# A change to a kernel

A Trainium2 kernel in raw Bass for eight cores. Each change is traced through the code before it is run; then its result is given, and at the end why.

## The inputs

From the reference program:

~~~python
kernel_name = 'mk_seq_postln_d1_jaxref_2048_fbcebd'
def setup_inputs(seed: int = 0):
    np.random.seed(seed)
    _w = jnp.asarray
    def _L0_attn_setup():
        import jax, jax.numpy as jnp
        import numpy as np
        D_MODEL = 2048
        N_HEADS = 16
        HEAD_DIM = D_MODEL // N_HEADS
        NEG_BIG = -1e+30
        key = jax.random.key(seed)
        ks = jax.random.split(key, 9)
        B, T = (2, 2048)
        s_in = 1.0 / np.sqrt(D_MODEL)
        s_hd = 1.0 / np.sqrt(D_MODEL)
        return {'q_input': jax.random.normal(ks[0], (B, T, D_MODEL), dtype=jnp.float32), 'Wq': jax.random.normal(ks[1], (D_MODEL, D_MODEL), dtype=jnp.float32) * s_in, 'bq': jnp.zeros((D_MODEL,), dtype=jnp.float32), 'Wk': jax.random.normal(ks[2], (HEAD_DIM, D_MODEL), dtype=jnp.float32) * s_in, 'bk': jnp.zeros((HEAD_DIM,), dtype=jnp.float32), 'Wv': jax.random.normal(ks[3], (HEAD_DIM, D_MODEL), dtype=jnp.float32) * s_in, 'bv': jnp.zeros((HEAD_DIM,), dtype=jnp.float32), 'Wo': jax.random.normal(ks[4], (D_MODEL, D_MODEL), dtype=jnp.float32) * s_hd, 'bo': jnp.zeros((D_MODEL,), dtype=jnp.float32)}
    _L0_attn_in = _L0_attn_setup()
    def _L0_ffn_setup():
        import jax, jax.numpy as jnp
        import numpy as np
        B, S, D, H = (4, 2048, 2048, 8192)
        def fwht(x):
            orig_shape = x.shape
            n = orig_shape[-1]
            x = x.reshape(-1, n)
            h = 1
            while h < n:
                xb = x.reshape(-1, n // (2 * h), 2, h)
                a = xb[:, :, 0, :]
                b = xb[:, :, 1, :]
                x = jnp.stack([a + b, a - b], axis=2).reshape(-1, n)
                h *= 2
            scale = jnp.asarray(1.0 / np.sqrt(n), dtype=x.dtype)
            return (x * scale).reshape(orig_shape)
        key = jax.random.key(seed)
        kx, k1, k2, k3 = jax.random.split(key, 4)
        x = jax.random.normal(kx, (B, S, D), dtype=jnp.float32)
        W1 = jax.random.normal(k1, (H, D), dtype=jnp.float32) * (1.0 / np.sqrt(D))
        W2 = jax.random.normal(k2, (D, H), dtype=jnp.float32) * (1.0 / np.sqrt(H))
        W3 = jax.random.normal(k3, (H, D), dtype=jnp.float32) * (1.0 / np.sqrt(D))
        return {'x': x, 'W1': W1, 'W2': W2, 'W3': W3}
    _L0_ffn_in = _L0_ffn_setup()
    _d = {
        "L0_attn_q_input": _L0_attn_in["q_input"],
        "L0_attn_Wq": _L0_attn_in["Wq"],
        "L0_attn_bq": _L0_attn_in["bq"],
        "L0_attn_Wk": _L0_attn_in["Wk"],
        "L0_attn_bk": _L0_attn_in["bk"],
        "L0_attn_Wv": _L0_attn_in["Wv"],
        "L0_attn_bv": _L0_attn_in["bv"],
        "L0_attn_Wo": _L0_attn_in["Wo"],
        "L0_attn_bo": _L0_attn_in["bo"],
        "L0_ffn_W1": _L0_ffn_in["W1"],
        "L0_ffn_W2": _L0_ffn_in["W2"],
        "L0_ffn_W3": _L0_ffn_in["W3"],
    }
    _x0 = _d["L0_attn_q_input"]
    _d["L0_attn_q_input"] = jax.random.normal(jax.random.fold_in(jax.random.key(seed), 1), (2, 4096, 2048), dtype=_x0.dtype)
    del _x0
    return _d
~~~

## The kernel

This version passes the check below. Parts that the changes do not touch are left out, as marked.

~~~python
import contextlib
import numpy as np
import ml_dtypes
import concourse.bass as bass
import concourse.mybir as mybir
from concourse.bass_utils import run_bass_kernel_spmd
F32 = mybir.dt.float32
BF16 = mybir.dt.bfloat16
U8 = mybir.dt.uint8
AF = mybir.ActivationFunctionType
AX = mybir.AxisListType
B, T, D, HN, HD, HF = 2, 4096, 2048, 16, 128, 8192
DC = D // 128
J = 8
NG = 4
SC = float(1.0 / np.sqrt(128.0))
FW = float(1.0 / np.sqrt(8192.0))
NEG = -1.0e30
EPS_LN = 1.0e-5
def build_program():
    nc = bass.Bass("TRN2", target_bir_lowering=False)
    XBT = nc.dram_tensor("XBT", [D, T], BF16, kind="ExternalInput")
    XTOWN = nc.dram_tensor("XTOWN", [128, DC * 1024], BF16, kind="ExternalInput")
    XOWN = nc.dram_tensor("XOWN", [1024, D], F32, kind="ExternalInput")
    WQS = nc.dram_tensor("WQS", [4, 128, 16 * 512], BF16, kind="ExternalInput")
    WKS = nc.dram_tensor("WKS", [128, DC * 128], BF16, kind="ExternalInput")
    WVS = nc.dram_tensor("WVS", [128, DC * 128], BF16, kind="ExternalInput")
    WOS = nc.dram_tensor("WOS", [4, 128, 16 * 512], BF16, kind="ExternalInput")
    W1S = nc.dram_tensor("W1S", [64, 128, DC * 128], BF16, kind="ExternalInput")
    W3S = nc.dram_tensor("W3S", [64, 128, DC * 128], BF16, kind="ExternalInput")
    W2T = nc.dram_tensor("W2T", [HF, D], BF16, kind="ExternalInput")
    BQC = nc.dram_tensor("BQC", [128, 16], F32, kind="ExternalInput")
    BKC = nc.dram_tensor("BKC", [128, 1], F32, kind="ExternalInput")
    BVC = nc.dram_tensor("BVC", [128, 1], F32, kind="ExternalInput")
    BOR = nc.dram_tensor("BOR", [1, D], F32, kind="ExternalInput")
    CONSTI = nc.dram_tensor("CONSTI", [128, 448], BF16, kind="ExternalInput")
    MASKI = nc.dram_tensor("MASKI", [128, 2048], F32, kind="ExternalInput")
    EPSI = nc.dram_tensor("EPSI", [128, 2], F32, kind="ExternalInput")
    OUT = nc.dram_tensor("OUT", [J, 128, D], F32, kind="ExternalOutput")
    W2P = nc.dram_tensor("W2P", [2, 64, 128, 1024], BF16)
    X1S = nc.dram_tensor("X1S", [J, 128, D], F32)
    stack = contextlib.ExitStack()
    with stack:
        ent = stack.enter_context
        def sem(name):
            return ent(nc.semaphore(name))
        GA = ent(nc.sbuf_tensor("GA", [128, 196608], U8))
        CB = ent(nc.sbuf_tensor("CB", [128, 448], BF16))
        BQ = ent(nc.sbuf_tensor("BQ", [128, 16], F32))
        BK = ent(nc.sbuf_tensor("BK", [128, 1], F32))
        BV = ent(nc.sbuf_tensor("BV", [128, 1], F32))
        BO2 = ent(nc.sbuf_tensor("BO2", [1, 2 * D], BF16))
        RR = ent(nc.sbuf_tensor("RR", [1, 1024], F32))
        RB2 = ent(nc.sbuf_tensor("RB2", [1, 1024], BF16))
        LNS = ent(nc.sbuf_tensor("LNS", [128, 64], F32))
        EPSB = ent(nc.sbuf_tensor("EPSB", [128, 2], F32))
        pb = [ent(nc.psum_tensor("pb%d" % i, [128, 512], F32)) for i in range(8)]
        dCB = sem("dCB")
        dMask = sem("dMask")
        dBQ = sem("dBQ")
        dEPS = sem("dEPS")
        dBK = sem("dBK")
        dBV = sem("dBV")
# ... lines 64 to 80 left out
        tK = sem("tK")
        tV = sem("tV")
        tVT = sem("tVT")
        tP0 = sem("tP0")
        tQ = sem("tQ")
        tQK = sem("tQK")
        tRS = sem("tRS")
        tRB = sem("tRB")
        tO = sem("tO")
        tXT = sem("tXT")
        tG = sem("tG")
        tL = sem("tL")
        tH = sem("tH")
        tDtau = sem("tDtau")
        tDend = sem("tDend")
        vBOd = sem("vBOd")
        vBOc = sem("vBOc")
        vP0 = sem("vP0")
        vMask = sem("vMask")
        vPair = sem("vPair")
        vRS = sem("vRS")
        vRec = sem("vRec")
        vAT = sem("vAT")
        vO = sem("vO")
        vBN = sem("vBN")
        vAggr = sem("vAggr")
        vMR = sem("vMR")
        vNB = sem("vNB")
        vXC = sem("vXC")
# ... lines 110 to 115 left out
        sQ = sem("sQ")
        sE = sem("sE")
        sLn = sem("sLn")
        sRs = sem("sRs")
# ... lines 120 to 123 left out
        sHid = sem("sHid")
        block = ent(nc.Block())
        GB = GA.bitcast(BF16)
        GF = GA.bitcast(F32)
        def vb(off, n):
            return GB[:, off // 2: off // 2 + n]
        def vf(off, n):
            return GF[:, off // 4: off // 4 + n]
        O_R = 0
        O_XTB = 0
        O_WQ = 0
        O_HID = 0
        O_KT = 65536
        O_VP = 73728
        O_MASK = 81920
        O_PB = 90112
        O_RECB = 98304
        O_VT = 102400
        O_P0 = 104448
        O_S1 = 104448
        O_KSQ = 120832
        O_B = 131072
        O_C = 163840
        R = vf(O_R, J * D)
        kT = vb(O_KT, 4096)
        vP = vb(O_VP, 4096)
        maskP = vf(O_MASK, 2048)
        pbuf = [vb(O_PB + i * 1024, 512) for i in range(8)]
        recB = [vf(O_RECB + i * 2048, 512) for i in range(2)]
        vTs = [vb(O_VT + i * 1024, 512) for i in range(2)]
        qT = vb(O_B, DC * 1024)
        woB = [vb(O_B + i * 16384, 8192) for i in range(2)]
        x1T = vb(O_B, DC * 1024)
        S1g = vf(O_B, 4 * D)
        xTown = vb(O_C, DC * 1024)
        attnT = vb(O_C, DC * 1024)
        hid = vb(O_HID, 64 * 1024)
        S1 = [vf(O_S1 + i * 8192, 2048) for i in range(2)]
        p0_wi = [vb(O_P0 + k * 4096, 2048) for k in range(2)]
        p0_st = [vb(O_P0 + 8192 + k * 4096, 2048) for k in range(2)]
        wkB = vb(O_B, 2048)
        wvB = vb(O_B + 4096, 2048)
        xtb = [vb(O_XTB + i * 16384, 8192) for i in range(2)]
        wqb = [vb(O_WQ + i * 16384, 8192) for i in range(2)]
        x1tm = [vb(O_KSQ + i * 4096, 2048) for i in range(2)]
        w1b = [vb(O_C + i * 4096, 2048) for i in range(2)]
        w3b = [vb(O_C + 8192 + i * 4096, 2048) for i in range(2)]
        silu = [vf(O_C + 16384 + i * 4096, 1024) for i in range(2)]
        hbuf = [vb(O_C + 24576 + i * 2048, 1024) for i in range(2)]
        NW2 = 4
        w2pb = [vb(O_C + i * 2048, 1024) for i in range(NW2)]
        x1rl = [vf(O_C + 8192 + i * 4096, 1024) for i in range(2)]
        outst = [vf(O_C + 16384 + i * 8192, 2048) for i in range(2)]
        IDN = CB[:, 0:128]
        H128 = CB[:, 128:256]
        H64 = CB[0:64, 256:320]
        H64B = CB[64:128, 256:320]
        ONEC = CB[:, 320:321]
        ONER = CB[0:1, 320:448]
        NU = J * NG
        NP0 = 64
        P0U = 16
        def n_exp(k, g):
            return NG * 4 * (k * (k + 1) // 2) + g * 4 * (k + 1)
        N_EXP = n_exp(J, 0)
        E_SW = n_exp(P0U // NG, P0U % NG)
        def score_bank(n):
            return (0, 1)[n % 2] if n < E_SW else (0, 1, 6, 7)[(n - E_SW) % 4]
        def tensor(e):
            def mm(out, lhsT, rhs, start, stop, tp=None):
                if tp is None:
                    return e.matmul(out, lhsT, rhs, start=start, stop=stop,
                                    skip_group_check=True)
                return e.matmul(out, lhsT, rhs, start=start, stop=stop,
                                skip_group_check=True, tile_position=tp)
            def p0_step(j):
                if j >= NP0:
                    return
                wi = p0_wi[j % 2]
                e.wait_ge(dP0in[j % 2], 32 * (j // 2 + 1))
                for q4 in range(4):
                    ps = pb[6 + q4 % 2]
                    if q4 < 2:
                        if j > 0:
                            e.wait_ge(vP0 if j % 2 == 0 else sP0, 4 * ((j - 1) // 2) + q4 + 3)
                    else:
                        e.wait_ge(sP0 if j % 2 == 0 else vP0, 4 * (j // 2) + q4 - 1)
                    mm(ps[0:64, :], H64, wi[0:64, q4 * 512:q4 * 512 + 512], True, True, tp=(0, 0))
                    mm(ps[64:128, :], H64B, wi[64:128, q4 * 512:q4 * 512 + 512], True, True,
                       tp=(64, 64)).then_inc(tP0, 1)
            j0 = 0
            e.wait_ge(dCB, 16)
            e.wait_ge(dWK, 16)
            e.wait_ge(dWV, 16)
            for blk in range(8):
# ... lines 219 to 232 left out
                for st in range(4):
                    sig = blk * 4 + st
                    if sig >= 2:
                        e.wait_ge(sVT, sig - 1)
                    mm(pb[4 + st % 2][:, 0:128], vTs[sl][:, st * 128:st * 128 + 128], IDN,
                       True, True).then_inc(tVT, 1)
                p0_step(j0)
                p0_step(j0 + 1)
# ... lines 241 to 244 left out
            for oq in range(4):
                sl = oq % 2
                e.wait_ge(dWQ[sl], 16 * (oq // 2 + 1))
                for ot in range(4):
# ... lines 249 to 252 left out
                    for c in range(DC):
                        for th in range(2):
                            m = mm(pb[bset + th][:],
                                   wqb[sl][:, c * 512 + ot * 128:c * 512 + ot * 128 + 128],
                                   xTown[:, c * 1024 + th * 512:c * 1024 + th * 512 + 512],
                                   c == 0, c == DC - 1)
                    m.then_inc(tQ, 1)
                    p0_step(j0)
                    j0 += 1
            qT3 = qT.rearrange("p (h x) -> p h x", x=1024)
            e.wait_ge(sVT, 32)
            e.wait_ge(sQ, 32)
            n = 0
            pair = 0
            def rb(u):
                e.wait_ge(vRS, 4 * u + 2)
                if u > 0:
                    e.wait_ge(vRec, u)
                mm(pb[5][:], ONER, RB2[0:1, 0:512], True, False)
                e.wait_ge(vRS, 4 * u + 4)
                mm(pb[5][:], ONER, RB2[0:1, 512:1024], False, True).then_inc(tRB, 1)
            for k in range(J):
                for g in range(NG):
                    u = k * NG + g
                    ntile = 4 * (k + 1)
                    n0 = n_exp(k, g)
                    def av(it):
                        nn = n0 + it
                        if it == 0 and u >= 2:
                            e.wait_ge(vAT, u - 1)
                        e.wait_ge(sE, nn + 1)
                        mm(pb[2 + g % 2][:], vP[:, it * 128:it * 128 + 128], pbuf[nn % 6],
                           it == 0, it == ntile - 1)
                        if it % 2 == 1:
                            p = nn // 2
                            e.wait_ge(vPair, p + 1)
                            if it == 1 and u > 0:
                                e.wait_ge(vRS, 4 * (u - 1) + 1)
                            mm(pb[4][0:1, :], ONEC, pbuf[6 + p % 2], it == 1,
                               it == ntile - 1).then_inc(tRS, 1)
                    for it in range(ntile):
                        nn = n0 + it
                        if nn < E_SW:
                            if nn >= 2:
                                e.wait_ge(sE, nn - 1)
                        elif nn - E_SW in (2, 3):
                            e.wait_ge(vP0, 4 * NP0 // 2)
                        elif nn - E_SW < 2:
                            e.wait_ge(sE, nn - 1)
                        else:
                            e.wait_ge(sE, nn - 3)
                        mm(pb[score_bank(nn)][:], kT[:, it * 128:it * 128 + 128],
                           qT3[:, 4 * g:4 * g + 4, k * 128:k * 128 + 128],
                           True, True).then_inc(tQK, 1)
                        if it == 2 and u > 0:
                            rb(u - 1)
                        if it >= 2:
                            av(it - 2)
                    av(ntile - 2)
                    av(ntile - 1)
                    p0_step(j0)
                    p0_step(j0 + 1)
                    j0 += 2
            rb(NU - 1)
            e.wait_ge(vAT, NU)
            e.wait_ge(vBOc, 4)
            for oc in range(4):
                sl = oc % 2
                e.wait_ge(dWO[sl], 16 * (oc // 2 + 1))
                for k in range(J):
                    c = oc * J + k
                    po = pb[k % 6]
                    if k >= 6:
                        e.wait_ge(vO, c - 5)
                    elif oc > 0:
                        e.wait_ge(vO, (oc - 1) * J + (k + 6 if k < 2 else k) + 1)
                    for h in range(HN):
                        mm(po[:], attnT[:, h * 1024 + k * 128:h * 1024 + k * 128 + 128],
                           woB[sl][:, h * 512:h * 512 + 512], h == 0, False)
                    mm(po[:], ONER, BO2[0:1, oc * 512:oc * 512 + 512], False, False)
                    mm(po[:], ONER, BO2[0:1, 2048 + oc * 512:2048 + oc * 512 + 512],
                       False, True).then_inc(tO, 1)
            for k in range(J):
                for c4 in range(4):
# ... lines 337 to 350 left out
                    m.then_inc(tXT, 1)
            def h128(tau):
                sl = tau % 2
                for th in range(2):
                    e.wait_ge(vHM, 2 * tau + th + 1)
                    mm(pb[4 * sl + th][:], H128, hbuf[sl][:, th * 512:th * 512 + 512],
                       True, True).then_inc(tH, 1)
            e.wait_ge(sXT, 4 * J)
            for tau in range(64):
# ... lines 360 to 385 left out
            for tg in range(2):
                for dh in range(2):
                    ps_ = 2 * tg + dh
                    for tau in range(64):
                        t = ps_ * 64 + tau
                        e.wait_ge(dW2[t % NW2], 16 * (t // NW2 + 1))
                        for tt in range(4):
# ... lines 393 to 400 left out
                            if tau == 63:
                                m.then_inc(tDend, 1)
                            elif tt == 3:
                                m.then_inc(tDtau, 1)
        def vector(e):
            def p0_step(j):
                if j >= NP0 or j % 2 == 0:
                    return
                for q4 in range(4):
                    e.wait_ge(tP0, 4 * j + q4 + 1)
                    if q4 == 0 and j >= 2:
                        e.wait_ge(dP0out[1], 32 * (j // 2))
                    e.tensor_copy(p0_st[1][:, q4 * 512:q4 * 512 + 512],
                                  pb[6 + q4 % 2][:]).then_inc(vP0, 1)
            e.wait_ge(dBOh, 16)
            for cc in range(4):
                sl = slice(cc * 512, cc * 512 + 512)
                e.wait_ge(dBOr, 16 * (cc + 1))
                if cc > 0:
                    e.wait_ge(vBOc, cc)
                e.tensor_sub(RR[0:1, 512:1024], RR[0:1, 0:512], BO2[0:1, sl]).then_inc(vBOd, 1)
                e.wait_ge(vBOd, cc + 1)
                e.tensor_copy(BO2[0:1, 2048 + cc * 512:2048 + cc * 512 + 512],
                              RR[0:1, 512:1024]).then_inc(vBOc, 1)
            j0 = 0
            for _ in range(16 + 16):
                p0_step(j0)
                j0 += 1
            attn4 = attnT.rearrange("p (h x) -> p h x", x=1024)
            def fin(u):
                k, g = u // NG, u % NG
                e.wait_ge(tRB, u + 1)
                if u >= 2:
                    e.wait_ge(vAT, u - 1)
                e.reciprocal(recB[u % 2], pb[5][:]).then_inc(vRec, 1)
                e.wait_ge(vRec, u + 1)
                if u == 0:
                    e.wait_ge(tQ, 16)
                e.tensor_mul(attn4[:, 4 * g:4 * g + 4, k * 128:k * 128 + 128],
                             pb[2 + g % 2][:], recB[u % 2]).then_inc(vAT, 1)
            e.wait_ge(dMask, 16)
            e.wait_ge(vBOc, 4)
            for k in range(J):
                for g in range(NG):
                    u = k * NG + g
                    ntile = 4 * (k + 1)
                    n0 = n_exp(k, g)
                    def pair_of(it):
                        p = (n0 + it) // 2
                        e.wait_ge(sE, n0 + it + 1)
                        if p >= 2:
                            e.wait_ge(tRS, p - 1)
                        e.tensor_add(pbuf[6 + p % 2], pbuf[(n0 + it - 1) % 6],
                                     pbuf[(n0 + it) % 6]).then_inc(vPair, 1)
                    for it in range(ntile):
                        if it >= 4 * k:
                            q4 = it - 4 * k
                            e.wait_ge(tQK, n0 + it + 1)
                            b = score_bank(n0 + it)
                            e.tensor_add(pb[b][:], pb[b][:],
                                         maskP[:, q4 * 512:q4 * 512 + 512]).then_inc(vMask, 1)
                        if it == 2 and u > 0:
                            fin(u - 1)
                        if it >= 2 and (it - 2) % 2 == 1:
                            pair_of(it - 2)
                    pair_of(ntile - 1)
                    e.wait_ge(tRS, n_exp(k, g) // 2 + ntile // 2)
                    e.tensor_scalar_add(RR[0:1, 0:512], pb[4][0:1, :], 1e-30).then_inc(vRS, 1)
                    e.wait_ge(vRS, 4 * u + 1)
                    if u > 0:
                        e.wait_ge(tRB, u)
                    e.tensor_copy(RB2[0:1, 0:512], RR[0:1, 0:512]).then_inc(vRS, 1)
                    e.wait_ge(vRS, 4 * u + 2)
                    e.tensor_sub(RR[0:1, 512:1024], RR[0:1, 0:512], RB2[0:1, 0:512]).then_inc(vRS, 1)
                    e.wait_ge(vRS, 4 * u + 3)
                    e.tensor_copy(RB2[0:1, 512:1024], RR[0:1, 512:1024]).then_inc(vRS, 1)
                    p0_step(j0)
                    p0_step(j0 + 1)
                    j0 += 2
            fin(NU - 1)
            e.wait_ge(dR, 16)
            for oc in range(4):
                for k in range(J):
                    e.wait_ge(tO, oc * J + k + 1)
                    e.tensor_add(R[:, k * 2048 + oc * 512:k * 2048 + oc * 512 + 512],
                                 pb[k % 6][:],
                                 R[:, k * 2048 + oc * 512:k * 2048 + oc * 512 + 512]).then_inc(vO, 1)
            def stats(x, i):
                st = LNS[:, (i % 2) * 32:(i % 2) * 32 + 32]
                for cc in range(4):
                    e.bn_stats(st[:, cc * 6:cc * 6 + 6],
                               x[:, cc * 512:cc * 512 + 512]).then_inc(vBN, 1)
                e.wait_ge(vBN, 4 * i + 4)
                e.bn_aggr(st[:, 24:26], st[:, 0:24]).then_inc(vAggr, 1)
                e.wait_ge(sRs, i + 1)
                e.tensor_mul(st[:, 28:29], st[:, 24:25], st[:, 27:28]).then_inc(vMR, 1)
                e.wait_ge(vMR, i + 1)
                e.tensor_scalar_mul(st[:, 29:30], st[:, 28:29], -1.0).then_inc(vNB, 1)
# ... lines 499 to 534 left out
        def scalar(e):
            def p0_step(j):
                if j >= NP0 or j % 2 == 1:
                    return
                for q4 in range(4):
                    e.wait_ge(tP0, 4 * j + q4 + 1)
                    if q4 == 0 and j >= 2:
                        e.wait_ge(dP0out[0], 32 * (j // 2))
                    e.copy(p0_st[0][:, q4 * 512:q4 * 512 + 512],
                           pb[6 + q4 % 2][:]).then_inc(sP0, 1)
            j0 = 0
            e.wait_ge(dBK, 16)
            e.wait_ge(dBV, 16)
            for blk in range(8):
                sl = blk % 2
                e.wait_ge(tK, blk + 1)
                e.activation(kT[:, blk * 512:blk * 512 + 512], pb[sl][:], AF.Identity,
                             bias=BK[:]).then_inc(sK, 1)
                e.wait_ge(tV, blk + 1)
                if blk >= 2:
                    e.wait_ge(tVT, 4 * (blk - 1))
                e.activation(vTs[sl], pb[2 + sl][:], AF.Identity, bias=BV[:]).then_inc(sV, 1)
                for st in range(4):
                    sig = blk * 4 + st
                    e.wait_ge(tVT, sig + 1)
                    e.copy(vP[:, sig * 128:sig * 128 + 128],
                           pb[4 + st % 2][:, 0:128]).then_inc(sVT, 1)
                p0_step(j0)
                p0_step(j0 + 1)
                j0 += 2
            e.wait_ge(dBQ, 16)
            for h in range(HN):
                bset = 0 if h % 2 == 0 else 2
                e.wait_ge(tQ, h + 1)
                for th in range(2):
                    e.activation(qT[:, h * 1024 + th * 512:h * 1024 + th * 512 + 512],
                                 pb[bset + th][:], AF.Identity, bias=BQ[:, h:h + 1]).then_inc(sQ, 1)
                p0_step(j0)
                j0 += 1
            nmask = 0
            for k in range(J):
                for g in range(NG):
                    ntile = 4 * (k + 1)
                    n0 = n_exp(k, g)
                    for it in range(ntile):
                        nn = n0 + it
                        if it >= 4 * k:
                            nmask += 1
                            e.wait_ge(vMask, nmask)
                        else:
                            e.wait_ge(tQK, nn + 1)
                        if nn >= 6:
                            e.wait_ge(tRS, nn // 2 - 2)
                        e.activation(pbuf[nn % 6], pb[score_bank(nn)][:], AF.Exp,
                                     scale=SC).then_inc(sE, 1)
                    p0_step(j0)
                    p0_step(j0 + 1)
                    j0 += 2
            def rstd(i):
                st = LNS[:, (i % 2) * 32:(i % 2) * 32 + 32]
                e.wait_ge(vAggr, i + 1)
                e.activation(st[:, 26:27], st[:, 25:26], AF.Ln, bias=EPSB[:, 1:2]).then_inc(sLn, 1)
                e.wait_ge(sLn, i + 1)
                e.activation(st[:, 27:28], st[:, 26:27], AF.Exp, scale=-0.5).then_inc(sRs, 1)
                e.wait_ge(sRs, i + 1)
                e.wait_ge(vNB, i + 1)
                return st
            e.wait_ge(dEPS, 16)
            e.wait_ge(tO, 4 * J)
            e.wait_ge(dP0out[0], 32 * 32)
            e.wait_ge(dP0out[1], 32 * 32)
            for k in range(J):
# ... lines 607 to 614 left out
                if k >= 2:
                    e.wait_ge(tXT, 4 * (k - 1))
                e.copy(x1tm[k % 2][:, 0:1024], S1[k % 2][:, 0:1024]).then_inc(sXC, 1)
                for c4 in range(4):
                    e.wait_ge(tXT, 4 * k + c4 + 1)
                    dst = x1T.rearrange("p (c x) -> p c x", x=1024)[
                        :, c4 * 4:c4 * 4 + 4, k * 128:k * 128 + 128]
                    e.copy(dst, pb[4 + c4 % 2][:].rearrange("p (c x) -> p c x", x=128)).then_inc(sXT, 1)
            def hid_out(tau):
                sl = tau % 2
                for th in range(2):
                    e.wait_ge(tH, 2 * tau + th + 1)
                    e.activation(hid[:, tau * 1024 + th * 512:tau * 1024 + th * 512 + 512],
                                 pb[4 * sl + th][:], AF.Identity, scale=FW).then_inc(sHid, 1)
# ... lines 629 to 641 left out
            for tg in range(2):
                for tt in range(4):
# ... lines 644 to 648 left out
                    e.activation(outst[m % 2], S1g[:, tt * 2048:tt * 2048 + 2048], AF.Identity,
                                 bias=st[:, 29:30], scale=st[:, 27:28]).then_inc(sNM, 1)
        def gpsimd(e):
            srcs = W2T.rearrange("(a i) d -> i a d", i=128)
            def p0_step(j):
                if j >= NP0:
                    return
                wi = p0_wi[j % 2]
                if j >= 2:
                    e.wait_ge(tP0, 4 * (j - 1))
                e.dma_start(wi[0:64, :], srcs[2 * j]).then_inc(dP0in[j % 2], 16)
                e.dma_start(wi[64:128, :], srcs[2 * j + 1]).then_inc(dP0in[j % 2], 16)
# ... lines 661 to 684 left out
            for u in range(NU):
                p0_step(j0)
                p0_step(j0 + 1)
                j0 += 2
            e.wait_ge(vAT, NU)
            for oc in range(4):
                sl = oc % 2
# ... lines 692 to 719 left out
            for i in range(2):
                e.wait_ge(dOUT[i], 64)
        def sync(e):
            dsts = W2P.rearrange("a t i d -> i t a d", i=128)
            def p0_step(j):
                if j >= NP0:
                    return
                stb = p0_st[j % 2]
                sA = stb[0:64, :].rearrange("p (a d) -> p a d", a=2)
                sB = stb[64:128, :].rearrange("p (a d) -> p a d", a=2)
                e.wait_ge(sP0 if j % 2 == 0 else vP0, 4 * (j // 2) + 4)
                e.dma_start(dsts[2 * j], sA).then_inc(dP0out[j % 2], 16)
                e.dma_start(dsts[2 * j + 1], sB).then_inc(dP0out[j % 2], 16)
            e.dma_start(CB[:], CONSTI[:]).then_inc(dCB, 16)
            e.dma_start(maskP, MASKI[:]).then_inc(dMask, 16)
            e.dma_start(BQ[:], BQC[:]).then_inc(dBQ, 16)
            e.dma_start(EPSB[:], EPSI[:]).then_inc(dEPS, 16)
            e.dma_start(BK[:], BKC[:]).then_inc(dBK, 16)
            e.dma_start(BV[:], BVC[:]).then_inc(dBV, 16)
            for cc in range(4):
                if cc > 0:
                    e.wait_ge(vBOd, cc)
                e.dma_start(RR[0:1, 0:512], BOR[0:1, cc * 512:cc * 512 + 512]).then_inc(dBOr, 16)
            for j in range(32):
                p0_step(j)
# ... lines 745 to 773 left out
def _host_inputs(inputs):
# ... lines 775 to 787 left out
    C = np.ascontiguousarray
    bfc = ml_dtypes.bfloat16
    WQS = C(Wq.reshape(4, 512, 16, 128).transpose(0, 3, 2, 1)).reshape(4, 128, 16 * 512).astype(bfc)
    WOS = C(Wo.reshape(4, 512, 16, 128).transpose(0, 3, 2, 1)).reshape(4, 128, 16 * 512).astype(bfc)
    WKS = C(Wk.reshape(128, 16, 128).transpose(2, 1, 0)).reshape(128, 16 * 128).astype(bfc)
    WVS = C(Wv.reshape(128, 16, 128).transpose(2, 1, 0)).reshape(128, 16 * 128).astype(bfc)
    W1S = C(W1.reshape(64, 128, 16, 128).transpose(0, 3, 2, 1)).reshape(64, 128, 2048).astype(bfc)
    W3S = C(W3.reshape(64, 128, 16, 128).transpose(0, 3, 2, 1)).reshape(64, 128, 2048).astype(bfc)
    W2Tc = C(W2.T).astype(bfc)
    BQCa = C(bq.reshape(16, 128).T)
    BKCa = C(bk.reshape(128, 1))
    BVCa = C(bv.reshape(128, 1))
    BORa = C(bo.reshape(1, D))
    bf = ml_dtypes.bfloat16
    CONST = np.zeros((128, 448), dtype=bf)
    CONST[:, 0:128] = np.eye(128, dtype=bf)
    def hadamard(n):
        M = np.array([[1.0]], dtype=np.float32)
        while M.shape[0] < n:
            M = np.block([[M, M], [M, -M]])
        return M
    CONST[:, 128:256] = hadamard(128).astype(bf)
    CONST[0:64, 256:320] = hadamard(64).astype(bf)
    CONST[64:128, 256:320] = hadamard(64).astype(bf)
    CONST[:, 320:448] = np.ones((128, 128), dtype=bf)
    EPSIv = np.zeros((128, 2), dtype=f32)
    EPSIv[:, 0] = 1e-30
    EPSIv[:, 1] = EPS_LN
    in_maps = []
    for core in range(8):
        b, r = core // 4, core % 4
        xb = x[b]
        xbT = C(xb.T).astype(bfc)
        xown = C(xb.reshape(32, 128, D)[r::4].reshape(1024, D))
        xTown = C(xown.reshape(8, 128, 16, 128).transpose(3, 2, 0, 1)).reshape(128, 16 * 1024).astype(bfc)
        sp = np.arange(128)[:, None]
        tp = np.arange(128)[None, :]
        maskP = np.zeros((128, 2048), dtype=f32)
        for q in range(4):
            m = np.where(q * 128 + sp >= r * 128 + tp, NEG, 0.0).astype(f32)
            maskP[:, q * 512:(q + 1) * 512] = np.tile(m, (1, 4))
        in_maps.append({
            "XBT": xbT, "XTOWN": xTown, "XOWN": xown,
            "WQS": WQS, "WKS": WKS, "WVS": WVS, "WOS": WOS,
            "W1S": W1S, "W3S": W3S, "W2T": W2Tc,
            "BQC": BQCa, "BKC": BKCa, "BVC": BVCa, "BOR": BORa,
            "CONSTI": CONST, "MASKI": maskP,
            "EPSI": EPSIv,
        })
    return in_maps
def kernel(**inputs):
    in_maps = _host_inputs(inputs)
    nc = build_program()
    res = run_bass_kernel_spmd(nc, in_maps, core_ids=list(range(8)))
    out = np.empty((B, T, D), dtype=np.float32)
    for core in range(8):
        b, r = core // 4, core % 4
        o = np.asarray(res.results[core]["OUT"])
        for j in range(J):
            t0 = (4 * j + r) * 128
            out[b, t0:t0 + 128, :] = o[j]
    return out
~~~

## The check

Each version is built for the chip and then run in the instruction-level simulator with its race detector on. The run must end, and the outputs must be finite and agree with the reference within bounds. A version can fail by a data race, a semaphore race, a deadlock, NaN or inf, wrong values, a read of memory that it has not written, or a refusal by the build. The simulator fills memory that was never written with NaN and refuses most reads of bytes that still belong to an earlier tile. The race detector takes semaphore waits and drains, with what follows from them, as order. Queue order serves between TensorE's matmuls and transposes, except in the row-tile case below; on another engine it does not order a compute instruction's write after an earlier compute instruction's read, whatever the distance. It also counts as data races, when nothing orders them, two engines on one PSUM bank and 32-partition quadrant, reads included; two matmuls from different row tiles of one tiling mode into one bank and quadrant; and two Pool instructions in which different Q7 cores both read or both write the same 16 partitions, the cores being counted from each operand's start partition. A wait on an engine's compute instruction covers its earlier compute instructions. Most reads of SBUF or PSUM bytes last written under another tensor's name are refused, padding included.

## Change 1, to the kernel above

~~~diff
--- before.py
+++ after.py
@@ -34,7 +34,7 @@
     BVC = nc.dram_tensor("BVC", [128, 1], F32, kind="ExternalInput")
     BOR = nc.dram_tensor("BOR", [1, D], F32, kind="ExternalInput")
     CONSTI = nc.dram_tensor("CONSTI", [128, 448], BF16, kind="ExternalInput")
-    MASKI = nc.dram_tensor("MASKI", [128, 2048], F32, kind="ExternalInput")
+    MASKI = nc.dram_tensor("MASKI", [128, 128], F32, kind="ExternalInput")
     EPSI = nc.dram_tensor("EPSI", [128, 2], F32, kind="ExternalInput")
     OUT = nc.dram_tensor("OUT", [J, 128, D], F32, kind="ExternalOutput")
     W2P = nc.dram_tensor("W2P", [2, 64, 128, 1024], BF16)
@@ -51,10 +51,11 @@
         BV = ent(nc.sbuf_tensor("BV", [128, 1], F32))
         BO2 = ent(nc.sbuf_tensor("BO2", [1, 2 * D], BF16))
         RR = ent(nc.sbuf_tensor("RR", [1, 1024], F32))
-        RB2 = ent(nc.sbuf_tensor("RB2", [1, 1024], BF16))
+        RS = ent(nc.sbuf_tensor("RS", [128, 16], F32))
         LNS = ent(nc.sbuf_tensor("LNS", [128, 64], F32))
         EPSB = ent(nc.sbuf_tensor("EPSB", [128, 2], F32))
-        pb = [ent(nc.psum_tensor("pb%d" % i, [128, 512], F32)) for i in range(8)]
+        PS = ent(nc.psum_tensor("PS", [128, 4096], F32))
+        pb = [PS[:, i * 512:i * 512 + 512] for i in range(8)]
         dCB = sem("dCB")
         dMask = sem("dMask")
         dBQ = sem("dBQ")
@@ -84,8 +85,8 @@
         tP0 = sem("tP0")
         tQ = sem("tQ")
         tQK = sem("tQK")
-        tRS = sem("tRS")
-        tRB = sem("tRB")
+        tAV = sem("tAV")
+        tAT = sem("tAT")
         tO = sem("tO")
         tXT = sem("tXT")
         tG = sem("tG")
@@ -97,9 +98,10 @@
         vBOc = sem("vBOc")
         vP0 = sem("vP0")
         vMask = sem("vMask")
-        vPair = sem("vPair")
-        vRS = sem("vRS")
+        vInit = sem("vInit")
+        vSum = sem("vSum")
         vRec = sem("vRec")
+        vAN = sem("vAN")
         vAT = sem("vAT")
         vO = sem("vO")
         vBN = sem("vBN")
@@ -135,9 +137,10 @@
         O_HID = 0
         O_KT = 65536
         O_VP = 73728
-        O_MASK = 81920
-        O_PB = 90112
-        O_RECB = 98304
+        O_MASK = 82432
+        O_PB = 82944
+        O_PD = 89088
+        O_AN = 97280
         O_VT = 102400
         O_P0 = 104448
         O_S1 = 104448
@@ -146,10 +149,13 @@
         O_C = 163840
         R = vf(O_R, J * D)
         kT = vb(O_KT, 4096)
-        vP = vb(O_VP, 4096)
-        maskP = vf(O_MASK, 2048)
-        pbuf = [vb(O_PB + i * 1024, 512) for i in range(8)]
-        recB = [vf(O_RECB + i * 2048, 512) for i in range(2)]
+        VW = 136
+        vP = vb(O_VP, 32 * VW)
+        vP3 = vP.rearrange("p (s x) -> p s x", x=VW)
+        maskP = vf(O_MASK, 128)
+        pbuf = [vb(O_PB + i * 1024, 512) for i in range(6)]
+        pdiag = [vb(O_PD + i * 1024, 512) for i in range(8)]
+        attn = [vb(O_AN + i * 1024, 512) for i in range(2)]
         vTs = [vb(O_VT + i * 1024, 512) for i in range(2)]
         qT = vb(O_B, DC * 1024)
         woB = [vb(O_B + i * 16384, 8192) for i in range(2)]
@@ -178,17 +184,27 @@
         H128 = CB[:, 128:256]
         H64 = CB[0:64, 256:320]
         H64B = CB[64:128, 256:320]
-        ONEC = CB[:, 320:321]
         ONER = CB[0:1, 320:448]
         NU = J * NG
         NP0 = 64
         P0U = 16
         def n_exp(k, g):
             return NG * 4 * (k * (k + 1) // 2) + g * 4 * (k + 1)
-        N_EXP = n_exp(J, 0)
+        def n_full(k, g):
+            return n_exp(k, g) - 4 * (k * NG + g)
         E_SW = n_exp(P0U // NG, P0U % NG)
         def score_bank(n):
             return (0, 1)[n % 2] if n < E_SW else (0, 1, 6, 7)[(n - E_SW) % 4]
+        def p_tile(k, g, it):
+            if it < 4 * k:
+                return pbuf[(n_full(k, g) + it) % 6]
+            return pdiag[((k * NG + g) % 2) * 4 + it - 4 * k]
+        def cols(k, it):
+            return slice(max(0, it - 4 * k) * 32, 128)
+        def av_bank(u):
+            return 2 + 2 * (u % 2)
+        def heads(t):
+            return t.rearrange("p (h x) -> p h x", h=4)
         def tensor(e):
             def mm(out, lhsT, rhs, start, stop, tp=None):
                 if tp is None:
@@ -262,34 +278,28 @@
             qT3 = qT.rearrange("p (h x) -> p h x", x=1024)
             e.wait_ge(sVT, 32)
             e.wait_ge(sQ, 32)
-            n = 0
-            pair = 0
-            def rb(u):
-                e.wait_ge(vRS, 4 * u + 2)
-                if u > 0:
-                    e.wait_ge(vRec, u)
-                mm(pb[5][:], ONER, RB2[0:1, 0:512], True, False)
-                e.wait_ge(vRS, 4 * u + 4)
-                mm(pb[5][:], ONER, RB2[0:1, 512:1024], False, True).then_inc(tRB, 1)
+            e.wait_ge(vInit, 2)
+            def turn(u):
+                e.wait_ge(vAN, u + 1)
+                for j in range(4):
+                    m = mm(pb[av_bank(u)][:, j * 128:j * 128 + 128],
+                           attn[u % 2][:, j * 128:j * 128 + 128], IDN, True, True)
+                m.then_inc(tAT, 1)
             for k in range(J):
                 for g in range(NG):
                     u = k * NG + g
                     ntile = 4 * (k + 1)
                     n0 = n_exp(k, g)
                     def av(it):
-                        nn = n0 + it
                         if it == 0 and u >= 2:
                             e.wait_ge(vAT, u - 1)
-                        e.wait_ge(sE, nn + 1)
-                        mm(pb[2 + g % 2][:], vP[:, it * 128:it * 128 + 128], pbuf[nn % 6],
-                           it == 0, it == ntile - 1)
-                        if it % 2 == 1:
-                            p = nn // 2
-                            e.wait_ge(vPair, p + 1)
-                            if it == 1 and u > 0:
-                                e.wait_ge(vRS, 4 * (u - 1) + 1)
-                            mm(pb[4][0:1, :], ONEC, pbuf[6 + p % 2], it == 1,
-                               it == ntile - 1).then_inc(tRS, 1)
+                        e.wait_ge(sE, n0 + it + 1)
+                        for j in range(4):
+                            o = av_bank(u) * 512 + j * 256
+                            m = mm(PS[:, o:o + 129],
+                                   p_tile(k, g, it)[:, j * 128:j * 128 + 128],
+                                   vP3[:, it, 0:129], it == 0 and j % 2 == 0, it == ntile - 1)
+                        m.then_inc(tAV, 1)
                     for it in range(ntile):
                         nn = n0 + it
                         if nn < E_SW:
@@ -301,19 +311,20 @@
                             e.wait_ge(sE, nn - 1)
                         else:
                             e.wait_ge(sE, nn - 3)
-                        mm(pb[score_bank(nn)][:], kT[:, it * 128:it * 128 + 128],
-                           qT3[:, 4 * g:4 * g + 4, k * 128:k * 128 + 128],
+                        cs = cols(k, it)
+                        mm(heads(pb[score_bank(nn)])[:, :, cs], kT[:, it * 128:it * 128 + 128],
+                           qT3[:, 4 * g:4 * g + 4, k * 128 + cs.start:k * 128 + 128],
                            True, True).then_inc(tQK, 1)
-                        if it == 2 and u > 0:
-                            rb(u - 1)
                         if it >= 2:
                             av(it - 2)
+                        if it == 3 and u > 0:
+                            turn(u - 1)
                     av(ntile - 2)
                     av(ntile - 1)
                     p0_step(j0)
                     p0_step(j0 + 1)
                     j0 += 2
-            rb(NU - 1)
+            turn(NU - 1)
             e.wait_ge(vAT, NU)
             e.wait_ge(vBOc, 4)
             for oc in range(4):
@@ -427,57 +438,59 @@
                 p0_step(j0)
                 j0 += 1
             attn4 = attnT.rearrange("p (h x) -> p h x", x=1024)
-            def fin(u):
+            def divide(u):
+                ps = PS[:, av_bank(u) * 512:av_bank(u) * 512 + 1024].rearrange("p (h x) -> p h x", h=4)
+                rs = RS[:, (u % 2) * 8:(u % 2) * 8 + 4]
+                rec = RS[:, (u % 2) * 8 + 4:(u % 2) * 8 + 8]
+                e.wait_ge(tAV, n_exp(*divmod(u + 1, NG)))
+                e.tensor_scalar_add(rs, ps[:, :, 128], 1e-30).then_inc(vSum, 1)
+                e.wait_ge(vSum, u + 1)
+                e.reciprocal(rec, rs).then_inc(vRec, 1)
+                e.wait_ge(vRec, u + 1)
+                if u >= 2:
+                    e.wait_ge(tAT, u - 1)
+                e.tensor_mul(heads(attn[u % 2]), ps[:, :, 0:128],
+                             rec.unsqueeze(2).to_broadcast([128, 4, 128])).then_inc(vAN, 1)
+            def turned(u):
                 k, g = u // NG, u % NG
-                e.wait_ge(tRB, u + 1)
-                if u >= 2:
-                    e.wait_ge(vAT, u - 1)
-                e.reciprocal(recB[u % 2], pb[5][:]).then_inc(vRec, 1)
-                e.wait_ge(vRec, u + 1)
                 if u == 0:
                     e.wait_ge(tQ, 16)
-                e.tensor_mul(attn4[:, 4 * g:4 * g + 4, k * 128:k * 128 + 128],
-                             pb[2 + g % 2][:], recB[u % 2]).then_inc(vAT, 1)
+                e.wait_ge(tAT, u + 1)
+                e.tensor_copy(attn4[:, 4 * g:4 * g + 4, k * 128:k * 128 + 128],
+                              heads(pb[av_bank(u)])).then_inc(vAT, 1)
+            e.wait_ge(tVT, 32)
+            e.memset(vP3[:, :, 128:129], 1.0).then_inc(vInit, 1)
+            e.memset(vb(O_PD, 8 * 512), 0.0).then_inc(vInit, 1)
             e.wait_ge(dMask, 16)
-            e.wait_ge(vBOc, 4)
+            mask3 = maskP.rearrange("p (h x) -> p h x", h=4)
             for k in range(J):
                 for g in range(NG):
                     u = k * NG + g
-                    ntile = 4 * (k + 1)
                     n0 = n_exp(k, g)
-                    def pair_of(it):
-                        p = (n0 + it) // 2
-                        e.wait_ge(sE, n0 + it + 1)
-                        if p >= 2:
-                            e.wait_ge(tRS, p - 1)
-                        e.tensor_add(pbuf[6 + p % 2], pbuf[(n0 + it - 1) % 6],
-                                     pbuf[(n0 + it) % 6]).then_inc(vPair, 1)
-                    for it in range(ntile):
-                        if it >= 4 * k:
-                            q4 = it - 4 * k
-                            e.wait_ge(tQK, n0 + it + 1)
-                            b = score_bank(n0 + it)
-                            e.tensor_add(pb[b][:], pb[b][:],
-                                         maskP[:, q4 * 512:q4 * 512 + 512]).then_inc(vMask, 1)
-                        if it == 2 and u > 0:
-                            fin(u - 1)
-                        if it >= 2 and (it - 2) % 2 == 1:
-                            pair_of(it - 2)
-                    pair_of(ntile - 1)
-                    e.wait_ge(tRS, n_exp(k, g) // 2 + ntile // 2)
-                    e.tensor_scalar_add(RR[0:1, 0:512], pb[4][0:1, :], 1e-30).then_inc(vRS, 1)
-                    e.wait_ge(vRS, 4 * u + 1)
+                    def mask(q4):
+                        it = 4 * k + q4
+                        e.wait_ge(tQK, n0 + it + 1)
+                        b = heads(pb[score_bank(n0 + it)])[:, :, q4 * 32:q4 * 32 + 32]
+                        e.tensor_add(b, b, mask3).then_inc(vMask, 1)
+                    if k == 0:
+                        mask(0)
+                        mask(1)
                     if u > 0:
-                        e.wait_ge(tRB, u)
-                    e.tensor_copy(RB2[0:1, 0:512], RR[0:1, 0:512]).then_inc(vRS, 1)
-                    e.wait_ge(vRS, 4 * u + 2)
-                    e.tensor_sub(RR[0:1, 512:1024], RR[0:1, 0:512], RB2[0:1, 0:512]).then_inc(vRS, 1)
-                    e.wait_ge(vRS, 4 * u + 3)
-                    e.tensor_copy(RB2[0:1, 512:1024], RR[0:1, 512:1024]).then_inc(vRS, 1)
+                        divide(u - 1)
+                    if k == 0:
+                        mask(2)
+                        mask(3)
+                    if u > 0:
+                        turned(u - 1)
+                    if k > 0:
+                        for q4 in range(4):
+                            mask(q4)
                     p0_step(j0)
                     p0_step(j0 + 1)
                     j0 += 2
-            fin(NU - 1)
+            divide(NU - 1)
+            turned(NU - 1)
+            e.wait_ge(vBOc, 4)
             e.wait_ge(dR, 16)
             for oc in range(4):
                 for k in range(J):
@@ -571,7 +584,11 @@
                                  pb[bset + th][:], AF.Identity, bias=BQ[:, h:h + 1]).then_inc(sQ, 1)
                 p0_step(j0)
                 j0 += 1
+            full = [n_exp(k, g) + it for k in range(J) for g in range(NG) for it in range(4 * k)]
+            def full_at(f):
+                return full[f]
             nmask = 0
+            e.wait_ge(vInit, 2)
             for k in range(J):
                 for g in range(NG):
                     ntile = 4 * (k + 1)
@@ -583,9 +600,14 @@
                             e.wait_ge(vMask, nmask)
                         else:
                             e.wait_ge(tQK, nn + 1)
-                        if nn >= 6:
-                            e.wait_ge(tRS, nn // 2 - 2)
-                        e.activation(pbuf[nn % 6], pb[score_bank(nn)][:], AF.Exp,
+                        f = n_full(k, g) + it
+                        if it < 4 * k and f >= 6:
+                            e.wait_ge(tAV, full_at(f - 6) + 1)
+                        elif it >= 4 * k and g + k * NG >= 2:
+                            e.wait_ge(tAV, n_exp(*divmod(g + k * NG - 1, NG)))
+                        cs = cols(k, it)
+                        e.activation(heads(p_tile(k, g, it))[:, :, cs],
+                                     heads(pb[score_bank(nn)])[:, :, cs], AF.Exp,
                                      scale=SC).then_inc(sE, 1)
                     p0_step(j0)
                     p0_step(j0 + 1)
@@ -818,14 +840,11 @@
         b, r = core // 4, core % 4
         xb = x[b]
         xbT = C(xb.T).astype(bfc)
-        xown = C(xb.reshape(32, 128, D)[r::4].reshape(1024, D))
+        xown = C(xb.reshape(8, 4, 4, 32, D)[:, :, r].reshape(1024, D))
         xTown = C(xown.reshape(8, 128, 16, 128).transpose(3, 2, 0, 1)).reshape(128, 16 * 1024).astype(bfc)
         sp = np.arange(128)[:, None]
-        tp = np.arange(128)[None, :]
-        maskP = np.zeros((128, 2048), dtype=f32)
-        for q in range(4):
-            m = np.where(q * 128 + sp >= r * 128 + tp, NEG, 0.0).astype(f32)
-            maskP[:, q * 512:(q + 1) * 512] = np.tile(m, (1, 4))
+        tp = np.arange(32)[None, :]
+        maskP = np.tile(np.where(sp >= r * 32 + tp, NEG, 0.0).astype(f32), (1, 4))
         in_maps.append({
             "XBT": xbT, "XTOWN": xTown, "XOWN": xown,
             "WQS": WQS, "WKS": WKS, "WVS": WVS, "WOS": WOS,
@@ -843,7 +862,5 @@
     for core in range(8):
         b, r = core // 4, core % 4
         o = np.asarray(res.results[core]["OUT"])
-        for j in range(J):
-            t0 = (4 * j + r) * 128
-            out[b, t0:t0 + 128, :] = o[j]
+        out[b].reshape(8, 4, 4, 32, D)[:, :, r] = o.reshape(8, 4, 32, D)
     return out
~~~

### Trace

1. The diff, in order.
   - MASKI shrinks to [128,128].
   - RB2 goes and RS [128,16] F32 arrives. PS [128,4096] F32 replaces eight PSUM tensors, and `pb[i]` becomes a 512-column slice.
   - Semaphores tRS, tRB, vPair and vRS go; tAV, tAT, vInit, vSum and vAN arrive.
   - Offsets move: O_MASK 82432, O_PB 82944, O_PD 89088, O_AN 97280. vP is 32 slots of VW = 136, viewed as vP3. pdiag and attn are new; recB goes.
   - Helpers: n_full, p_tile, cols, av_bank, heads.
   - Tensor: `turn`, an AV with P as the stationary operand and V plus a ones column as the moving one, and scores on `cs` columns.
   - Vector: `divide`, `turned`, two memsets, a 32-column mask.
   - Scalar: the exp goes to p_tile with new tAV waits.
   - Host: the token split becomes `[:, :, r]` over 32-row blocks, and so does the output.

2. Space inside GA. vP is 32*136*2 = 8704 bytes, 73728 to 82432. The mask's 512 bytes end at 82944. pbuf takes 6144, to 89088. pdiag takes 8192, to 97280. attn takes 2048, to 99328, below O_VT 102400. There is no overlap. PS is 16 KiB per partition, exactly PSUM.

3. Host mapping. Column q*32+i of own tile k is token k*512 + q*128 + r*32 + i. For key tile 4k+q4, blocks q < q4 are excluded by `cols`, block q4 needs the mask `sp >= r * 32 + tp`, and later blocks are fully visible. The mask is tiled by 4 heads, matching `mask3`. The output reshape inverts the input split. Token 0 has sum 0 + 1e-30 and numerator 0, giving 0. The mapping is right.

4. Scores and mask. The output `heads(pb[..])[:, :, cs]` is [128,4,128-32*q4], and the qT3 slice has the same shape. The mask add has one PSUM input and one SBUF input, written as fp32. It waits tQK, the exp waits vMask, and bank reuse waits sE. Nothing is loose here.

5. Is the AV accumulation legal with two groups in one bank? av_bank(u) is 2 or 4, and `o = av_bank(u) * 512 + j * 256` puts j=0,1 in the first bank and j=2,3 in the next. `start` is set for `it == 0 and j % 2 == 0`. By the Trainium skill's page on PSUM, the first start clears the whole bank's bits, so j=1 without start overwrites its disjoint columns. Each output of 129 columns stays inside its bank. The groups are correct.

6. Could the PSUM handoff race? divide(u) waits tAV >= n_exp of u+1, hence every AV of u. turn(u) waits vAN >= u+1, and turned(u) waits tAT >= u+1. av(0) of u+2 waits `vAT, u - 1` with its own u, meaning turned(u) is done. u=0 and u=1 use banks 2,3 and 4,5, last read by scalar and covered by sVT 32 and sQ 32. All pairs are ordered.

7. RS and attn reuse. At u=2, reciprocal rewrites rec slot 0, read by the multiply of u=0. Vector has already waited tAT 1 in turned(0), and that increment follows vAN 1. The attn slot is guarded by tAT >= u-1. rs is guarded by the earlier vRec wait. These hold.

8. Does anything deadlock? At u=1 (k=0) vector does mask 0, mask 1, divide(0), mask 2, mask 3, turned(0). Tensor issues score 2 after exp 0, av(0), score 3, av(1), then turn(0), which needs only divide(0). For k>0 the first four tiles need no mask, so turn at it==3 waits only on divide. Full exp f waits for the AV of f-6, issued earlier. The diagonal exp of u waits for the AVs through u-2. At the end, divide(31), turn(31) and turned(31) follow in turn. No cycle appears.

9. The pdiag zeros. Exp for q4 writes only columns from 32*q4 in each head, and the slot for a given q4 is fixed, so the lower columns keep the memset zeros. Scalar and tensor both wait vInit 2. Those bytes are written before use.

10. Who writes vP3? The reader is `vP3[:, it, 0:129]`, elements 136*it to 136*it+128. The only printed V writer is scalar's `e.copy(vP[:, sig * 128:sig * 128 + 128], ...)`. It is printed in full and lies between the hunk ending at old line 483 and the one starting at 571, so it is unchanged. It writes elements 128*sig to 128*sig+127, a pitch of 128. The pitches disagree.
   - it=0: reads 0..128, V tile 0 correct plus a one at 128.
   - it=1: reads 136..264, that is V tile 1 from column 8 on, then V tile 2's first columns, with a one at 264. Wrong values.
   - it=15: reads 2040..2168, where V tile 15 begins at 1920.
   - it=30: reads 4080..4208. The copies end at 4095.
   - it=31: reads 4216..4344, entirely beyond the copies.

11. Do the memset and these copies race, since they now overlap? Memset elements 3936 and 4072 lie in copies 30 and 31, and `e.wait_ge(tVT, 32)` alone does not cover those copies. But vector first ran p0_step(31), waiting tP0 >= 128. Tensor's step 31 waited sP0 >= 64, an increment scalar makes after all 32 V copies. The chain orders the memset after them, so no race. The ones therefore simply overwrite V values.

12. Does anything write elements 4096..4351, bytes 81920..82432, before k=7? The old mask began at 81920; the new one begins at 82432. xtb and wqb end at 32768, R at 65536, kT at 73728. The memset writes only elements 136*s+128: in this range 4208 and 4344. hid covers these bytes only much later. The left-out lines of gpsimd and sync name buffers not seen, but no declared view other than vP and the later hid covers this range. So 4096..4207 and 4216..4343 have never been written.

13. Consequence. In u=28 (k=7, g=0, ntile=32), av(30) streams elements 4096..4207, which the simulator holds as NaN. av(31) adds more. A zero in pdiag times NaN is still NaN, so most output columns of the group become NaN, pass through divide and turn into attnT, and reach x1 and OUT for that token tile.

14. Ranking. No race or cycle was found. The wrong V values from u=0, it=1 are certain but finite, and would be judged only in the output comparison. The NaN from never-written bytes at u=28 is certain on every schedule and surfaces during the run. It is at root a read of unwritten memory. Since such bytes are filled with NaN and GA is one tensor under one name, NaN is the likelier form of the report. The forecast is failure by NaN, with the unwritten-read label close behind and wrong values third.

Verdict before the run: it produces NaN or inf (chance of passing: 2 in 100).

### Result

The version read memory that it had not written, or went out of bounds.

~~~text
RuntimeError: Attempt to read data for sbuf tensor GA (id: 6) accessed memory that's partially uninitialized
~~~

## Trying a fix

Steps 10, 12 and 13 found it: the message's partially uninitialized read of `GA` (its id 6) matches `av(30)`, fed by scalar's V copy at pitch 128. That copy must use `vP3`'s pitch of `VW`; it is the only printed V writer, so shifting readers instead would abandon the ones column.

~~~diff
--- before.py
+++ after.py
@@ -571,5 +571,5 @@
                     sig = blk * 4 + st
                     e.wait_ge(tVT, sig + 1)
-                    e.copy(vP[:, sig * 128:sig * 128 + 128],
+                    e.copy(vP3[:, sig, 0:128],
                            pb[4 + st % 2][:, 0:128]).then_inc(sVT, 1)
                 p0_step(j0)
~~~

Slot sig now holds V tile sig in elements 0 to 127 and the memset's one in element 128, so all 129 streamed elements are written; padding 129 to 135 stays unread. Copies end at element 4343, inside vP's 4352. Copies and memset no longer share bytes, and the existing waits remain. The remaining risk is a second fault in later code that the early stop hid; the traced waits and host mapping make that unlikely. Chance of passing: 90 in 100.

The patched version passed the check.

The run confirms that the copy at `VW`'s pitch removes the refused read, and the check found no second fault behind it; the patched version was not run on a chip. The patch cures the fault: it changes where V lands, adds no wait and gives up no part of the change. The run tested this one hunk alone.

## Why change 1 failed

The deciding rule comes from the check, which fails a read of memory that the version has not written, and the run applied it to bytes inside one tensor. Before the change the copy and the AV matmul both used pitch 128, so each tile read was exactly a tile copied.

A chip would be harmed too: by the code's own arithmetic, tiles 1 to 30 take in V from the wrong columns, and tiles 30 and 31 take in leftover bytes (not run).

The trace in hindsight. The cause was right, but the forecast form was not: it put NaN first, and the run reported the unwritten read itself. Step 10 decided it by setting the reader's pitch against that of the unchanged copy.

Step 14 is false in "NaN is the likelier form of the report". The simulator stopped at the read, so the spread of NaN told in step 13 was never reached.

Step 12 rested partly on left-out gpsimd and sync lines for its claim that nothing but the memset writes the 512 bytes from 81920 before `k=7`. The refusal, gone once the copy alone was moved, makes that very likely. The patched version bears out the finding of no race or cycle in steps 6 to 8, for the simulator only.

To carry over. When a change gives a buffer a new per-tile pitch for its reader, compute the last element each unchanged writer reaches and compare it, tile by tile, with what the reader takes. If the reader is a plain matmul, as here, and takes from SBUF an element that no writer reaches, forecast the refused read before any NaN it would cause.
